# Re-staging both ends of layer 0: start-up statistics and weight transposes, the last chunk's normalise and q/k steps moved into layer 1, and the fallback threshold

A Trainium2 kernel in raw Bass, reviewed for correctness before it was run.

## The reference

~~~python
import numpy as np
import jax
import jax.numpy as jnp
def _softmax(x, axis=-1):
    return jax.nn.softmax(x, axis=axis)
def _gelu(x):
    return jax.nn.gelu(x, approximate=True)
def _silu(x):
    return jax.nn.silu(x)
def _sigmoid(x):
    return jax.nn.sigmoid(x)
def _layernorm(x, axis=-1, eps=1e-05):
    m = jnp.mean(x, axis=axis, keepdims=True)
    v = jnp.var(x, axis=axis, keepdims=True)
    return (x - m) / jnp.sqrt(v + eps)
def _scatter_add(tgt, idx, src, axis=0):
    return tgt.at[idx].add(src)
def _segment_sum(src, seg, n):
    return jax.ops.segment_sum(src, seg, n)
kernel_name = 'mk_adj_preln_d2_adj_r2_3fe8db'
def setup_inputs(seed: int=0):
    np.random.seed(seed)
    _w = jnp.asarray
    def _rec_inputs():
        import jax
        import jax.numpy as jnp
        _gk = jax.random.key(seed)
        x = -0.0005207 + 1.001 * jax.random.normal(jax.random.fold_in(_gk, 1), (4096, 128), jnp.float32)
        _w = (1.0 + jnp.arange(4096, dtype=jnp.float32)) ** (-0.5)
        _w = _w / _w.mean()
        _pij = jnp.clip(0.000976562 * _w[:, None] * _w[None, :], 0.0, 1.0)
        _a = jax.random.uniform(jax.random.fold_in(_gk, 2), (4096, 4096)) < _pij
        _a = jnp.logical_or(_a, jnp.eye(4096, dtype=bool))
        _af = _a.astype(jnp.float32)
        _af = _af * jax.random.uniform(jax.random.fold_in(_gk, 3), (4096, 4096), jnp.float32, 0.05, 1)
        adj = _af
        return (x, adj)
    x, adj = _rec_inputs()
    def _L0_gnn_setup():
        import jax, jax.numpy as jnp
        import numpy as np
        N, DIM = (8192, 128)
        def _gru_cell(x, h, W_ih, W_hh, b_ih, b_hh):
            gi = x @ W_ih.T + b_ih
            gh = h @ W_hh.T + b_hh
            i_r, i_z, i_n = jnp.split(gi, 3, axis=-1)
            h_r, h_z, h_n = jnp.split(gh, 3, axis=-1)
            r = jax.nn.sigmoid(i_r + h_r)
            z = jax.nn.sigmoid(i_z + h_z)
            n = jnp.tanh(i_n + r * h_n)
            return (1.0 - z) * n + z * h
        key = jax.random.key(seed)
        ks = jax.random.split(key, 8)
        states = jax.random.normal(ks[0], (N, DIM), dtype=jnp.float32)
        adj = jax.random.uniform(ks[1], (N, N), dtype=jnp.float32)
        s = 1.0 / np.sqrt(DIM)
        W_msg = jax.random.uniform(ks[2], (DIM, DIM), minval=-s, maxval=s, dtype=jnp.float32)
        b_msg = jax.random.uniform(ks[3], (DIM,), minval=-s, maxval=s, dtype=jnp.float32)
        W_ih = jax.random.uniform(ks[4], (3 * DIM, DIM), minval=-s, maxval=s, dtype=jnp.float32)
        W_hh = jax.random.uniform(ks[5], (3 * DIM, DIM), minval=-s, maxval=s, dtype=jnp.float32)
        b_ih = jax.random.uniform(ks[6], (3 * DIM,), minval=-s, maxval=s, dtype=jnp.float32)
        b_hh = jax.random.uniform(ks[7], (3 * DIM,), minval=-s, maxval=s, dtype=jnp.float32)
        return {'states': states, 'adj': adj, 'W_msg': W_msg, 'b_msg': b_msg, 'W_ih': W_ih, 'W_hh': W_hh, 'b_ih': b_ih, 'b_hh': b_hh}
    _L0_gnn_all = _L0_gnn_setup()
    _L0_gnn_in = {k: v for k, v in _L0_gnn_all.items() if k in ('W_msg', 'b_msg', 'W_ih', 'W_hh', 'b_ih', 'b_hh')}
    del _L0_gnn_all
    def _L1_gnn_setup():
        import jax, jax.numpy as jnp
        import numpy as np
        N = 4096
        D = 128
        EPS = 1e-07
        NEG = -1000000000.0
        key = jax.random.key(seed)
        kx, ka, kb = jax.random.split(key, 3)
        x = jax.random.normal(kx, (N, D), dtype=jnp.float32)
        adj = jax.random.randint(ka, (N, N), 0, 2).astype(jnp.float32)
        adj = adj.at[jnp.arange(N), jnp.arange(N)].set(1.0)
        beta = jax.random.uniform(kb, (1,), dtype=jnp.float32)
        return {'x': x, 'adj': adj, 'beta': beta}
    _L1_gnn_all = _L1_gnn_setup()
    _L1_gnn_in = {k: v for k, v in _L1_gnn_all.items() if k in ('beta',)}
    del _L1_gnn_all
    return {'x': x, 'adj': adj, 'L0_gnn_W_msg': _L0_gnn_in['W_msg'], 'L0_gnn_b_msg': _L0_gnn_in['b_msg'], 'L0_gnn_W_ih': _L0_gnn_in['W_ih'], 'L0_gnn_W_hh': _L0_gnn_in['W_hh'], 'L0_gnn_b_ih': _L0_gnn_in['b_ih'], 'L0_gnn_b_hh': _L0_gnn_in['b_hh'], 'L1_gnn_beta': _L1_gnn_in['beta']}
def reference(x, adj, L0_gnn_W_msg, L0_gnn_b_msg, L0_gnn_W_ih, L0_gnn_W_hh, L0_gnn_b_ih, L0_gnn_b_hh, L1_gnn_beta):
    import jax
    import jax.numpy as jnp
    def _L0_gnn_ref(states, adj, W_msg, b_msg, W_ih, W_hh, b_ih, b_hh):
        import jax, jax.numpy as jnp
        import numpy as np
        N, DIM = (8192, 128)
        def _gru_cell(x, h, W_ih, W_hh, b_ih, b_hh):
            gi = x @ W_ih.T + b_ih
            gh = h @ W_hh.T + b_hh
            i_r, i_z, i_n = jnp.split(gi, 3, axis=-1)
            h_r, h_z, h_n = jnp.split(gh, 3, axis=-1)
            r = jax.nn.sigmoid(i_r + h_r)
            z = jax.nn.sigmoid(i_z + h_z)
            n = jnp.tanh(i_n + r * h_n)
            return (1.0 - z) * n + z * h
        agg = adj @ states
        msg = jax.nn.relu(agg @ W_msg.T + b_msg)
        return _gru_cell(msg, states, W_ih, W_hh, b_ih, b_hh)
    def _L1_gnn_ref(x, adj, beta):
        import jax, jax.numpy as jnp
        import numpy as np
        N = 4096
        D = 128
        EPS = 1e-07
        NEG = -1000000000.0
        norm2 = jnp.linalg.norm(x, axis=1, keepdims=True)
        cos = beta * (x @ x.T) / (norm2 @ norm2.T + EPS)
        masked = cos + (1.0 - adj) * NEG
        P = jax.nn.softmax(masked, axis=1)
        return P @ x
    h = jnp.maximum(_layernorm(x, axis=-1), 0.0)
    x = x + _L0_gnn_ref(h, adj, L0_gnn_W_msg, L0_gnn_b_msg, L0_gnn_W_ih, L0_gnn_W_hh, L0_gnn_b_ih, L0_gnn_b_hh)
    h = jnp.maximum(_layernorm(x, axis=-1), 0.0)
    x = x + _L1_gnn_ref(h, adj, L1_gnn_beta)
    return x
_drawn_inputs = setup_inputs
def setup_inputs(seed=0):
    import zlib
    import numpy as np
    out = dict(_drawn_inputs(seed))
    spreads = {}
    factors = {'L0_gnn_b_msg': 6.7, 'L0_gnn_b_ih': 2.681, 'L0_gnn_b_hh': 4.664}
    for name, (base, spread) in spreads.items():
        noise = np.random.default_rng([zlib.crc32(name.encode()), seed]).standard_normal(out[name].shape)
        drawn = base * np.exp(spread * noise) if base else spread * noise
        out[name] = jnp.asarray(drawn.astype(out[name].dtype))
    for name, factor in factors.items():
        out[name] = (out[name] * factor).astype(out[name].dtype)
    return out
~~~

## The kernel before

This version passed the check below.

Parts that the change does not touch are left out, as marked.

~~~python
import concourse.bass as bass
from concourse import mybir
from contextlib import ExitStack
def gnn_gru_then_masked_attention(
    nc: bass.Bass,
    x: bass.AP,
    adj: bass.AP,
    W_msg: bass.AP,
    b_msg: bass.AP,
    W_ih: bass.AP,
    W_hh: bass.AP,
    b_ih: bass.AP,
    b_hh: bass.AP,
    beta: bass.AP,
    out: bass.AP,
):
    f32, f16, i32 = mybir.dt.float32, mybir.dt.float16, mybir.dt.int32
    ALU = mybir.AluOpType
    ACT = mybir.ActivationFunctionType
    AX = mybir.AxisListType
    N, D = x.shape
    P = 128
    QD = 32
    G = 16
    NT = N // P
    R = 4
    CH = R * P
    NC = N // CH
    PIECE = 512
    NP = N // PIECE
    KB = PIECE // P
    NK = N // P
    SLOTS = 4
    NPAIR = NK // 2
    NGRP = 4
    NWHOLE, NTURN, NSPLIT = 2, 2, 4
    AHEAD = 3
    NB = 4
    W = 2 * D + 1
    LN_EPS = 1e-5
    EPS = 1e-7
    NORM_INV_MAX = -0.7071
    NEG = 1e9
    H_SCALE = 2.0 ** 8
    A_SCALE = 2.0 ** 10
    Q_SCALE = 2.0 ** 8
    L_SCALE = Q_SCALE * Q_SCALE
    P_LOG_SCALE = 6.931471805599453
# ... lines 49 to 51 left out
    out_v = out.rearrange("(b p j) d -> p b j d", p=P, j=R)
    def tile_cols(ap, j):
        return ap.rearrange("p (i j) -> p j i", j=R)[:, j, :]
    ctx = ExitStack()
    with ctx:
        def sb(name, shape, dt):
            return ctx.enter_context(nc.sbuf_tensor(name, shape, dt))
        def sem(name):
            return ctx.enter_context(nc.semaphore(name))
# ... lines 61 to 135 left out
        ps = ctx.enter_context(nc.psum_tensor("ps", [P, 8, 512], f32))
# ... lines 137 to 228 left out
        ODD = [p for p in range(NPAIR) if not even(p)]
        GATE = 14
# ... lines 231 to 236 left out
        def _(sp):
            def load(c, pc, waits, layer):
# ... lines 239 to 241 left out
                if pc % 2:
                    for a in range(4):
                        sp.dma_start(ring_q[slot][QD * a:QD * (a + 1), :, :],
                                     adj_q[c, pc, a, :, :, :]).then_inc((s_ring1 if layer else s_ring)[slot], 16)
                else:
                    sp.dma_start(ring[:, slot, :, :], adj_v[:, c, :, pc * PIECE:(pc + 1) * PIECE])\
                      .then_inc((s_ring1 if layer else s_ring)[slot], 16)
            def free0(c, pc):
                return [(s_mxd, NP * c + pc + 1)]
# ... lines 251 to 282 left out
        def _(pool):
            seq = [0]
            def link(ins):
                seq[0] += 1
                ins.then_inc(pool_seq, 1)
                pool.wait_ge(pool_seq, seq[0])
            nc.gpsimd.memset(ident[:, :], 0.0).then_inc(s_ident0, 1)
            pool.wait_ge(s_ident0, 1)
            nc.gpsimd.affine_select(out=ident[:, :], in_=ident[:, :], compare_op=ALU.not_equal, fill=1.0,
                                    base=0, pattern=[[-1, P]], channel_multiplier=1).then_inc(s_ident, 1)
            nc.gpsimd.memset(minus_one[:, :], -1.0)
            nc.gpsimd.memset(vals[:, :, 2 * D:2 * D + 1], H_SCALE).then_inc(s_ones, 1)
            def lo(c, p):
                n = nth(c, p)
                b = n_of(p) % NSPLIT
                pool.wait_ge(s_hi, n + 1)
                nc.gpsimd.tensor_tensor(split_lo[:, b, :], turned[:, n_of(p) % NTURN, :, :].rearrange("p j n -> p (j n)"),
                                        split_hi[:, b, :], ALU.subtract).then_inc(s_lo, 1)
            def scale_h0(m):
                pool.wait_ge(s_z0, m + 1)
                pool.wait_ge(s_rs0, min(m, 1) + 1)
                s8 = slice(8 * m, 8 * m + 8)
                nc.gpsimd.tensor_tensor(h0[:, s8, :], h0[:, s8, :], rs[:, s8].unsqueeze(2).broadcast_to([P, 8, D]),
                                        ALU.mult).then_inc(s_h0, 1)
            def stage_h(g):
                pool.wait_ge(s_h0, NGRP)
                nc.gpsimd.tensor_copy(h_st[:, :, :], h0[:, bass.ds(g * R, R), :]).then_inc(s_hst, 1)
            def gate(g, base):
                pool.wait_ge(s_nT, g + 1)
                nc.gpsimd.tensor_tensor(dT[:, :], hT[:, :], nT[:, :], ALU.subtract).then_inc(pool_seq, 1)
                pool.wait_ge(pool_seq, base + 1)
                nc.gpsimd.tensor_tensor(dT[:, :], dT[:, :], zT[:, :], ALU.mult).then_inc(pool_seq, 1)
                pool.wait_ge(pool_seq, base + 2)
                nc.gpsimd.tensor_tensor(dT[:, :], dT[:, :], nT[:, :], ALU.add).then_inc(s_g, 1)
            def h1(g):
                pool.wait_ge(s_rs, g + 1)
                nc.gpsimd.tensor_tensor(h1s[:, :, :], z1[:, :, :], h_scale[:, :].unsqueeze(2).broadcast_to([P, R, D]),
                                        ALU.mult).then_inc(s_h1, 1)
                nc.gpsimd.tensor_tensor(norm_t[:, :], va2[:, 0:R], rs2[:, 0:R], ALU.mult).then_inc(pool_norm, 1)
                pool.wait_ge(pool_norm, 2 * g + 1)
                nc.gpsimd.tensor_tensor(norm_inv[:, bass.ds(g * R, R)], norm_t[:, :], rs2[:, R:2 * R],
                                        ALU.mult).then_inc(pool_norm, 1)
            def vals_lo(g):
                pool.wait_ge(s_vh, g + 1)
                nc.gpsimd.tensor_tensor(vals[:, bass.ds(g * R, R), 0:D], h1s[:, :, :],
                                        vals[:, bass.ds(g * R, R), D:2 * D], ALU.subtract).then_inc(s_vl, 1)
            scale_h0(0)
            for p in ODD:
                lo(0, p)
                if p == 3:
                    for m in range(1, NGRP):
                        scale_h0(m)
            stage_h(0)
            def chunk0(c, older):
                for p in ODD:
                    if p == GATE:
                        gate(c - 1, 2 * (c - 1))
                    lo(c, p)
                    if older and p == 7:
                        h1(c - 2)
                    if older and p == 11:
                        vals_lo(c - 2)
                stage_h(c)
# ... lines 346 to 348 left out
            def hold(i):
                nc.gpsimd.tensor_tensor(idle[:, i:i + 1], ident[:, 0:1], ident[:, 0:1], ALU.mult)
            def mask(c, pc):
                slot = pc % SLOTS
                if pc == 1:
                    pool.wait_ge(s_m, c + 1)
                pool.wait_ge(s_ring1[slot], 64 * (2 * c + 1 + pc // SLOTS))
                hold(pc)
                nc.gpsimd.tensor_scalar(ring[:, slot, :, :], ring[:, slot, :, :], -1.0, NEG * L_SCALE,
                                        ALU.add, ALU.mult).then_inc(pool_mask, 1)
                pool.wait_ge(pool_mask, NP // 2 * c + pc // 2 + 1)
                nc.gpsimd.tensor_tensor(ring_q[slot], ring_q[slot], m_now[:, :].unsqueeze(2)
                                        .broadcast_to([P, G, P]), ALU.subtract).then_inc(s_mq, 1)
            def output(c, first):
                pool.wait_ge(s_den, c + 1)
                nc.gpsimd.tensor_tensor(o_t[:, :, :], sums[:, :, 0:D], sums[:, :, D:2 * D], ALU.add).then_inc(pool_out, 1)
                pool.wait_ge(pool_out, 2 * c + 1)
                nc.gpsimd.tensor_tensor(o_t[:, :, :], o_t[:, :, :], o_den[:, :].unsqueeze(2).broadcast_to([P, R, D]),
                                        ALU.mult).then_inc(pool_out, 1)
                pool.wait_ge(pool_out, 2 * c + 2)
                if not first:
                    pool.wait_ge(s_out, 16 * c)
                hold(NP)
                nc.gpsimd.tensor_tensor(o_st[:, :, :], o_t[:, :, :], xs[:, bass.ds(c * R, R), :], ALU.add).then_inc(s_o, 1)
            h1(NC - 2)
            vals_lo(NC - 2)
            mask(0, 1)
            h1(NC - 1)
            vals_lo(NC - 1)
            for pc in (3, 5, 7):
                mask(0, pc)
            def chunk1(c, first):
                for pc in (1, 3, 5, 7):
                    if pc == 5:
                        output(c - 1, first)
                    mask(c, pc)
            chunk1(1, True)
            with pool.Fori(2, NC) as c:
                chunk1(c, False)
            output(NC - 1, False)
        @block.scalar
        def _(act):
            for part, (b0, b1) in enumerate(((0, 2), (2, NC))):
                act.dma_start(xs[:, R * b0:R * b1, :].rearrange("p (b j) d -> p b (j d)", j=R),
                              x_v[:, b0:b1, :]).then_inc(s_x[part], 16)
            act.dma_start(w_nat[:, 0, :], W_msg).then_inc(s_w, 16)
            act.dma_start(w_nat[:, 1:4, :], W_ih.rearrange("(g e) d -> e g d", g=3)).then_inc(s_w, 16)
            act.dma_start(w_nat[:, 4:7, :], W_hh.rearrange("(g e) d -> e g d", g=3)).then_inc(s_w, 16)
            act.dma_start(b_m[:, :], b_msg.rearrange("(e a) -> e a", a=1)).then_inc(s_b, 16)
            act.dma_start(b_i[:, :], b_ih.rearrange("(g e) -> e g", g=3),
                          allow_slow_non_contiguous=True).then_inc(s_b, 16)
            act.dma_start(b_h[:, :], b_hh.rearrange("(g e) -> e g", g=3),
                          allow_slow_non_contiguous=True).then_inc(s_b, 16)
            act.dma_start(bt[:, :], beta.partition_broadcast(P)).then_inc(s_b, 16)
            act.wait_ge(s_wps, 1)
            nc.scalar.activation(wT[:, 0:4, :], ps[:, 6, :].rearrange("p (g n) -> p g n", g=4),
                                 ACT.Copy).then_inc(s_wsb, 1)
            nc.scalar.activation(wT[:, 4:7, :], ps[:, 7, 0:3 * P].rearrange("p (g n) -> p g n", g=3),
                                 ACT.Copy).then_inc(s_wsb, 1)
            def h_z(m):
                act.wait_ge(s_st, min(m, 1) + 1)
                for t in range(8 * m, 8 * m + 8):
                    last = nc.scalar.activation(h0[:, t, :], xs[:, t, :], ACT.Relu, bias=neg_mean[:, t:t + 1])
                last.then_inc(s_z0, 1)
            def h_hi(m):
                act.wait_ge(s_h0, m + 1)
                nc.scalar.activation(h0_hi[:, 4 * m:4 * m + 4, :], h0[:, 8 * m + 4:8 * m + 8, :], ACT.Copy,
                                     scale=H_SCALE).then_inc(s_h0hi, 1)
            def evacuate(c, p):
                n = nth(c, p)
                if even(p):
                    b = n_of(p) % NWHOLE
                    act.wait_ge(s_t, n + 1)
                    if p >= 4 or not (isinstance(c, int) and c == 0):
                        act.wait_ge(s_agg, NPAIR * c + p - 3)
                    nc.scalar.activation(whole[:, b, :], tile2[p % 2], ACT.Copy,
                                         scale=A_SCALE * H_SCALE).then_inc(s_w32, 1)
                else:
                    t, b = n_of(p) % NTURN, n_of(p) % NSPLIT
                    pair = turned[:, t, :, :].rearrange("p j n -> p (j n)")
                    act.wait_ge(s_tn, n + 1)
                    nc.scalar.activation(pair, pair, ACT.Copy, scale=A_SCALE).then_inc(s_ts, 1)
                    act.wait_ge(s_ts, n + 1)
                    if p >= 10 or not (isinstance(c, int) and c == 0):
                        act.wait_ge(s_agg, NPAIR * c + p - 7)
                    nc.scalar.activation(split_hi[:, b, :], pair, ACT.Copy).then_inc(s_hi, 1)
            def take_agg(g):
                act.wait_ge(s_agg, NPAIR * (g + 1))
                nc.scalar.activation(aggT[:, :], AGG, ACT.Copy, scale=1.0 / (H_SCALE * A_SCALE)).then_inc(s_aggT, 1)
            def take_qk(g):
                act.wait_ge(s_qps, g + 1)
                nc.scalar.activation(q_hi[:, bass.ds(g * CH, CH)], G6, ACT.Copy, scale=Q_SCALE)
                nc.scalar.activation(k_hi[:, bass.ds(g * CH, CH)], G6, ACT.Copy,
                                     scale=k_scale[:, :]).then_inc(s_qk, 1)
            def gru(g, p):
                if p == 4:
                    act.wait_ge(s_hTps, g + 1)
                    nc.scalar.activation(hT[:, :], G5, ACT.Copy).then_inc(s_hT, 1)
                    act.wait_ge(s_mps, g + 1)
                    nc.scalar.activation(msgT[:, :], G7, ACT.Relu, bias=b_m[:, :]).then_inc(s_msg, 1)
# ... lines 449 to 452 left out
                if p == 11:
                    act.wait_ge(s_tT, g + 1)
                    nc.scalar.activation(nT[:, :], tT[:, :], ACT.Tanh, bias=b_i[:, 2:3]).then_inc(s_nT, 1)
            def late(g, p):
                if p == 2:
                    act.wait_ge(s_z1, g + 1)
# ... lines 459 to 461 left out
                if p == 7:
                    take_qk(g)
                if p == 9:
                    act.wait_ge(s_h1, g + 1)
                    nc.scalar.activation(vals[:, bass.ds(g * R, R), D:2 * D], h1s[:, :, :], ACT.Copy).then_inc(s_vh, 1)
            h_z(0)
            for p in range(NPAIR):
                evacuate(0, p)
                if p == 1:
                    h_hi(0)
                if p == 2:
                    for m in range(1, NGRP):
                        h_z(m)
                if p in (4, 6, 8):
                    h_hi(p // 2 - 1)
            evacuate(1, 0)
            evacuate(1, 1)
            act.wait_ge(s_bias, 1)
            take_agg(0)
            def chunk0(c, older, final):
                for p in range(2, NPAIR):
                    evacuate(c, p)
                    gru(c - 1, p)
                    if older:
                        late(c - 2, p)
# ... lines 487 to 494 left out
            def less_one(c, m, r):
# ... lines 496 to 498 left out
                nc.scalar.activation(masks[:, m % 2, r, :], ring[:, pc % SLOTS, r, :], ACT.Identity,
                                     bias=minus_one[:, :]).then_inc(s_ma, 1)
            for p in range(2, NPAIR):
                gru(NC - 1, p)
                late(NC - 2, p)
                if p in (4, 8):
                    for r in range(R):
                        less_one(0, p // 4 - 1, r)
            for p in range(2, NPAIR):
                late(NC - 1, p)
            def probs(c, n):
                U = NK * c + n
                if tile_of(n)[2]:
                    act.wait_ge(s_am, NK // 2 * c + n // 2 + 1)
                else:
                    act.wait_ge(s_s, U + 1)
                if not (isinstance(c, int) and U < NB):
                    act.wait_ge(s_pv, U - NB + 1)
                nc.scalar.activation(p_hi[:, n % NB, :], ps[:, n % NB, :], ACT.Exp,
                                     bias=p_bias[:, :], scale=1.0 / L_SCALE)
                nc.scalar.activation(ps[:, n % NB, :], ps[:, n % NB, :], ACT.Exp,
                                     bias=p_bias[:, :], scale=1.0 / L_SCALE).then_inc(s_p, 1)
            def take_sums(c, first):
                act.wait_ge(s_pv, NK * (c + 1))
                if not first:
                    act.wait_ge(s_o, c)
                for r in (2, 3):
                    nc.scalar.activation(sums[:, r, :], accs[r][:, 0:W], ACT.Copy).then_inc(s_acca, 1)
            def chunk1(c, age, final):
                for n in range(NK):
                    if age and n == 2:
                        take_sums(c - 1, age == 1)
                    probs(c, n)
                    r, m = (n + 1) % 8, (n + 1) // 8 + 1
                    if r < R and (m < NGRP or not final) and not (n < 7 and age == 0):
                        less_one(*((c, m) if m < NGRP else (c + 1, m - NGRP)), r)
            chunk1(0, 0, False)
            chunk1(1, 1, False)
            with act.Fori(2, NC - 1) as c:
                chunk1(c, 2, False)
            chunk1(NC - 1, 2, True)
            take_sums(NC - 1, False)
            act.wait_ge(s_flag, 1)
            with act.If(act.value_load(flag[0:1, 0:1], min_val=0, max_val=1) > 0):
                with act.Fori(0, NC) as c:
                    for n in range(NK):
                        act.wait_ge(s_gl, NK * c + n + 1)
                        nc.scalar.activation(p_hi[:, 0, :], ps[:, 0, :], ACT.Exp, bias=p_bias[:, :], scale=1.0 / L_SCALE)
                        nc.scalar.activation(ps[:, 0, :], ps[:, 0, :], ACT.Exp, bias=p_bias[:, :],
                                             scale=1.0 / L_SCALE).then_inc(s_gp, 1)
        @block.vector
        def _(dve):
# ... lines 551 to 555 left out
            def rsqrt(y, a, t, h, chain):
                chain(nc.vector.tensor_scalar(y.bitcast(i32), a.bitcast(i32), -0.5, float(0x5F3759DF), ALU.mult, ALU.add))
                chain(nc.vector.tensor_scalar(h, a, -0.5, None, ALU.mult))
                for _ in range(3):
                    chain(nc.vector.tensor_tensor(t, y, y, ALU.mult))
                    chain(nc.vector.tensor_tensor(t, t, h, ALU.mult))
                    chain(nc.vector.scalar_tensor_tensor(out=y, in0=t, scalar=1.5, in1=y, op0=ALU.add, op1=ALU.mult))
            def statistics(t0, t1):
                dve.wait_ge(s_x[1] if t0 else s_x[0], 16)
                for t in range(t0, t1):
                    last = nc.vector.bn_stats(stats[:, t, :], xs[:, t, :])
# ... lines 567 to 570 left out
                s8 = slice(t0, t1)
                nc.vector.tensor_scalar(neg_mean[:, s8], mv[:, s8, 0], -1.0, None, ALU.mult).then_inc(s_st, 1)
                link(nc.vector.tensor_scalar(va[:, s8], mv[:, s8, 1], LN_EPS, None, ALU.add))
                rsqrt(rs[:, s8], va[:, s8], nt1[:, s8], nt2[:, s8], link)
                nc.vector.tensor_scalar(rs[:, s8], rs[:, s8], 1.0, None, ALU.mult).then_inc(s_rs0, 1)
            def h_lo(m):
                dve.wait_ge(s_h0hi, m + 1)
                nc.vector.scalar_tensor_tensor(out=h0_lo[:, 4 * m:4 * m + 4, :], in0=h0[:, 8 * m + 4:8 * m + 8, :],
                                               scalar=H_SCALE, in1=h0_hi[:, 4 * m:4 * m + 4, :],
                                               op0=ALU.mult, op1=ALU.subtract).then_inc(s_h0lo, 1)
            def turn(c, p):
                n, pc, j0 = nth(c, p), p // 2, 2 * (p % 2)
                if p % 2 == 0:
# ... lines 584 to 589 left out
            def row_max(c, pc):
                if pc % 2 == 0:
                    dve.wait_ge(s_t, nth(c, 2 * pc + 1) + 1)
                    nc.vector.tensor_reduce(mx[:, pc // 2, bass.ds(c, 1), :].rearrange("p a r -> p (a r)"),
                                            ring[:, pc % SLOTS, :, :], AX.X, ALU.max).then_inc(s_mxd, 1)
                else:
                    nc.vector.tensor_reduce(mxq[:, pc // 2, bass.ds(c * G, G)], ring_q[pc % SLOTS], AX.X,
                                            ALU.max).then_inc(s_mxd, 1)
            LINKS, NORM_LINKS = 3, 12
            def gru(g, stage):
                done = [1 if stage == "x1" else 0]
                def link_g(ins):
                    done[0] += 1
                    ins.then_inc(dve_gru, 1)
                    dve.wait_ge(dve_gru, LINKS * g + done[0])
                def link_n(ins):
# ... lines 606 to 613 left out
                if stage == "x1":
                    x1 = xs[:, bass.ds(g * R, R), :]
                    dve.wait_ge(s_gps, g + 1)
                    nc.vector.tensor_tensor(x1_st[:, :, :], G5.rearrange("p (r d) -> p r d", r=R), x1,
                                            ALU.add).then_inc(s_x1, 1)
                    dve.wait_ge(s_x1, g + 1)
                    nc.vector.tensor_scalar(xs[:, bass.ds(g * R, 2), :], x1_st[:, 0:2, :], 1.0, None, ALU.mult)
                    for r in range(R):
# ... lines 622 to 631 left out
                    if not (isinstance(g, int) and g == 0):
                        dve.wait_ge(pool_norm, 2 * g)
                    nc.vector.tensor_scalar(va2[:, 0:R], mv[:, 0:R, 1], LN_EPS, None, ALU.add)
                if stage == "norm":
# ... lines 636 to 639 left out
                    for r in range(R):
                        last = nc.vector.tensor_scalar(h1n[:, r, :], z1[:, r, :], rs2[:, R + r:R + r + 1], None,
                                                       ALU.mult)
                    last.then_inc(s_h1n, 1)
                if stage == "qk":
                    dve.wait_ge(s_qk, g + 1)
                    cols = bass.ds(g * CH, CH)
                    nc.vector.scalar_tensor_tensor(out=q_lo[:, cols], in0=G6, scalar=Q_SCALE, in1=q_hi[:, cols],
                                                   op0=ALU.mult, op1=ALU.subtract)
                    nc.vector.scalar_tensor_tensor(out=k_lo[:, cols], in0=G6, scalar=k_scale[:, :], in1=k_hi[:, cols],
                                                   op0=ALU.mult, op1=ALU.subtract).then_inc(s_qkl, 1)
            statistics(0, 8)
            turn(0, 2)
            turn(0, 3)
            statistics(8, NT)
            h_lo(0)
            row_max(0, 0)
            row_max(0, 1)
            for m in range(1, NGRP):
                turn(0, 4 * m + 2)
                row_max(0, 2 * m)
                h_lo(m)
                turn(0, 4 * m + 3)
                row_max(0, 2 * m + 1)
            turn(1, 2)
            dve.wait_ge(s_b, 64)
            nc.vector.tensor_tensor(b_rz[:, :], b_i[:, 0:2], b_h[:, 0:2], ALU.add)
            nc.vector.tensor_scalar(k_scale[:, :], bt[:, :], Q_SCALE, None, ALU.mult)
            link(nc.vector.tensor_scalar(bt_neg[:, :], bt[:, :], -1.0, None, ALU.mult))
            link(nc.vector.tensor_tensor(p_bias[:, :], bt[:, :], bt_neg[:, :], ALU.max))
# ... lines 670 to 715 left out
            nc.vector.tensor_scalar(m_now[:, :], m_quad[:, 0, :], 1.0, None, ALU.mult).then_inc(s_m, 1)
            gru(NC - 2, "qk")
            def scale_mask(c, m, r):
                dve.wait_ge(s_ma, NK // 2 * c + KB * m + r + 1)
                last = nc.vector.tensor_scalar(masks[:, m % 2, r, :], masks[:, m % 2, r, :], NEG * L_SCALE,
                                               m_row[:, bass.ds(c * R + r, 1)], ALU.mult, ALU.subtract)
                if r == R - 1:
                    last.then_inc(s_mk, 1)
            for stage in ("t", "x1", "norm", "qk"):
                gru(NC - 1, stage)
                if stage == "t":
                    for r in range(R):
                        scale_mask(0, 0, r)
                    dve.wait_ge(s_nT, NC)
                    link(nc.vector.tensor_tensor(dT[:, :], hT[:, :], nT[:, :], ALU.subtract))
# ... lines 731 to 740 left out
            def add_mask(c, i):
                bank = ps[:, (2 * i + 1) % NB, :]
                dve.wait_ge(s_s, NK * c + 2 * i + 2)
                dve.wait_ge(s_tm, NK // 2 * c + i + 1)
                nc.vector.tensor_tensor(bank, bank, turned_mask[:, i % 4, :], ALU.add).then_inc(s_am, 1)
            def probs_lo(c, n):
                dve.wait_ge(s_p, NK * c + n + 1)
# ... lines 748 to 759 left out
            def chunk1(c, age, final):
                for n in range(NK):
# ... lines 762 to 767 left out
                    if n % 2 and (i < NK // 2 or not final):
                        turn_mask(*((c, i) if i < NK // 2 else (c + 1, i - NK // 2)))
                    r, m = n % 8, n // 8 + 1
                    if r < R and (m < NGRP or not final) and not (m == 1 and age == 0):
                        scale_mask(*((c, m) if m < NGRP else (c + 1, m - NGRP)), r)
                    if n == 19 and not final:
                        nc.vector.tensor_scalar(m_now[:, :], m_quad[:, bass.ds(c + 1, 1), :].rearrange("p a m -> p (a m)"),
                                                1.0, None, ALU.mult).then_inc(s_m, 1)
                    if age and n == 1:
                        invert(c - 1)
                    if age == 0 and n == 14:
                        choose_path()
                take_sums(c, age == 0)
            def choose_path():
                dve.wait_ge(s_vl, NC)
                link(nc.vector.memset(worst[:, :], 0.0))
                link(nc.vector.tensor_reduce(worst[:, 0:1], norm_inv[:, :], AX.X, ALU.max))
                link(nc.vector.transpose(worst_t[:, :], worst[:, :]))
                link(nc.vector.tensor_reduce(worst[:, 0:1], worst_t[:, :], AX.X, ALU.max))
                for a in range(4):
                    last = nc.vector.tensor_scalar(worst_t[0:1, a:a + 1], worst[QD * a:QD * a + 1, 0:1], 1.0, None,
                                                   ALU.mult)
                link(last)
                link(nc.vector.tensor_reduce(worst[0:1, 0:1], worst_t[0:1, 0:4], AX.X, ALU.max))
                nc.vector.tensor_scalar(flag[0:1, :], worst[0:1, 0:1], NORM_INV_MAX, None, ALU.is_gt).then_inc(s_flag, 1)
            for i in range(3):
                turn_mask(0, i)
            add_mask(0, 0)
            probs_lo(0, 0)
            chunk1(0, 0, False)
            with dve.Fori(1, NC - 1) as c:
                chunk1(c, 1, False)
            chunk1(NC - 1, 1, True)
            invert(NC - 1)
            diag, ones, a_row, fac = (t[:, :] for t in (hT, rT, msgT, tT))
            diag = diag.rearrange("p (r n) -> p r n", r=R)
            GEN_LINKS = NP + 3 * NK + 5
            def general(c):
# ... lines 806 to 816 left out
                for pc in range(NP):
# ... lines 818 to 826 left out
                    for j in range(KB):
# ... lines 828 to 831 left out
                        link_c(nc.vector.tensor_tensor(fac, ps[:, 1, :], fac, ALU.mult))
                        nc.vector.tensor_tensor(ps[:, 0, :], ps[:, 0, :], fac, ALU.add).then_inc(s_gl, 1)
                        dve.wait_ge(s_gp, NK * c + n + 1)
                        nc.vector.tensor_tensor(p_lo[:, 0, :], ps[:, 0, :], p_hi[:, 0, :], ALU.subtract).then_inc(s_gpl, 1)
                dve.wait_ge(s_gpv, NK * (c + 1))
                for r in range(R):
# ... lines 838 to 845 left out
                dve.wait_ge(s_out, 16 * (NC + c))
                nc.vector.tensor_tensor(o_st[:, :, :], o_t[:, :, :], xs[:, bass.ds(c * R, R), :], ALU.add).then_inc(s_go, 1)
                assert done[0] == GEN_LINKS, done
            dve.wait_ge(s_flag, 1)
# ... lines 850 to 858 left out
                    general(c)
        @block.tensor
        def _(pe):
            def block_T(dst, src, first=True):
                return nc.tensor.matmul(dst, lhsT=src, rhs=ident[:, :], start=first, stop=True,
                                        is_transpose=True, skip_group_check=True)
            pe.wait_ge(s_w, 48)
            pe.wait_ge(s_ident, 1)
            for i in range(7):
                last = block_T(ps[:, 6 + i // 4, (i % 4) * P:(i % 4 + 1) * P], w_nat[:, i, :])
            last.then_inc(s_wps, 1)
            def transposes(c, p):
                n, pc = nth(c, p), p // 2
                if p % 2 == 0:
                    pe.wait_ge(s_ring[pc % SLOTS], 16 * (2 * c + 1 + pc // SLOTS))
                if p >= 4 or not (isinstance(c, int) and c == 0):
                    pe.wait_ge(s_w32, n - 1)
                for b in range(2):
                    for r in range(R):
                        last = block_T(tile2[p % 2][:, b * CH + r * P:b * CH + (r + 1) * P],
                                       tile_cols(ring[:, pc % SLOTS, r, :], 2 * (p % 2) + b))
                last.then_inc(s_t, 1)
            def aggregate(c, p):
                n, first_chunk = nth(c, p), isinstance(c, int) and c == 0
                if first_chunk and p % 2 == 0:
                    pe.wait_ge(s_h0 if even(p) else s_h0lo, p // 4 + 1)
                pe.wait_ge(s_w32 if even(p) else s_lo, n + 1)
                if p == 0 and not first_chunk:
                    pe.wait_ge(s_aggT, c)
# ... lines 888 to 899 left out
                last.then_inc(s_agg, 1)
            def gru(g, p, older=True):
                if p == 1:
                    pe.wait_ge(s_hst, g + 1)
                    if older:
                        pe.wait_ge(s_x1, g)
                    for r in range(R):
                        last = block_T(tile_cols(G5, r), h_st[:, r, :])
                    last.then_inc(s_hTps, 1)
                if p == 2:
                    pe.wait_ge(s_aggT, g + 1)
                    nc.tensor.matmul(G7, lhsT=wT[:, 0, :], rhs=aggT[:, :], start=True, stop=True).then_inc(s_mps, 1)
                if p == 5:
                    pe.wait_ge(s_msg, g + 1)
# ... lines 914 to 917 left out
                if p == 8:
                    pe.wait_ge(s_rz, g + 1)
                    if older:
                        pe.wait_ge(s_qkl, g)
                    nc.tensor.matmul(G6, lhsT=wT[:, 6, :], rhs=hT[:, :], start=True, stop=True)
                    nc.tensor.matmul(G7, lhsT=wT[:, 3, :], rhs=msgT[:, :], start=True, stop=True).then_inc(s_nps, 1)
                if p == 12:
                    pe.wait_ge(s_g, g + 1)
                    for r in range(R):
                        last = block_T(G5[:, r * P:(r + 1) * P], tile_cols(dT[:, :], r))
                    last.then_inc(s_gps, 1)
            def late(g, p):
                if p == 4:
                    pe.wait_ge(s_h1n, g + 1)
                    for r in range(R):
                        last = block_T(tile_cols(G6, r), h1n[:, r, :])
                    last.then_inc(s_qps, 1)
            def chunk0(c, age, final):
                for p in range(NPAIR):
                    if even((p + 3) % NPAIR) and not (final and p + 3 >= NPAIR):
                        transposes(c if p + 3 < NPAIR else c + 1, (p + 3) % NPAIR)
                    aggregate(c, p)
                    if age >= 1:
                        gru(c - 1, p, older=age >= 2)
                    if age >= 2:
                        late(c - 2, p)
            pe.wait_ge(s_wsb, 2)
            transposes(0, 0)
            transposes(0, 1)
            chunk0(0, 0, False)
            chunk0(1, 1, False)
            with pe.Fori(2, NC - 1) as c:
                chunk0(c, 2, False)
            chunk0(NC - 1, 2, True)
            for p in range(NPAIR):
                gru(NC - 1, p)
                late(NC - 2, p)
            late(NC - 1, 4)
            def logits(c, n):
                pc, j, odd = tile_of(n)
                U = NK * c + n
                if not odd and j == 0:
                    pe.wait_ge(s_mk, NGRP * c + pc // 2 + 1)
                if not (isinstance(c, int) and U < NB):
                    pe.wait_ge(s_pl, U - NB + 1)
                bank = ps[:, n % NB, :]
                if not odd:
                    for r in range(R):
# ... lines 966 to 971 left out
                last.then_inc(s_s, 1)
            def weigh(c, n):
                pc, j, _ = tile_of(n)
                pe.wait_ge(s_pl, NK * c + n + 1)
                for r in range(R):
                    if n == 0 and not (isinstance(c, int) and c == 0):
                        pe.wait_ge(s_accd if r < 2 else s_acca, 2 * c - 1 + r % 2)
                    hi = (tile_cols(p_hi[:, n % NB, :], r), 0)
                    lo = (tile_cols(p_lo[:, n % NB, :], r), D)
# ... lines 981 to 984 left out
                last.then_inc(s_pv, 1)
            def chunk1(c, final):
                for n in range(NK):
                    if n + AHEAD < NK:
                        logits(c, n + AHEAD)
                    elif not final:
                        logits(c + 1, n + AHEAD - NK)
                    weigh(c, n)
            pe.wait_ge(s_qkl, NC)
            pe.wait_ge(s_vl, NC)
            pe.wait_ge(s_ones, 1)
            for n in range(AHEAD):
                logits(0, n)
            chunk1(0, False)
            with pe.Fori(1, NC - 1) as c:
                chunk1(c, False)
            chunk1(NC - 1, True)
            def general(c):
                pe.wait_ge(s_gdiag, c + 1)
                for r in range(R):
                    last = nc.tensor.matmul(tile_cols(ps[:, 2, :], r), lhsT=rT[:, 0:P], rhs=hT[:, r * P:(r + 1) * P],
                                            start=True, stop=True, skip_group_check=True)
                last.then_inc(s_gbc, 1)
# ... lines 1008 to 1035 left out
_INS = ["x", "adj", "L0_gnn_W_msg", "L0_gnn_b_msg", "L0_gnn_W_ih", "L0_gnn_W_hh", "L0_gnn_b_ih", "L0_gnn_b_hh",
        "L1_gnn_beta"]
_OUTS = [((4096, 128), "float32")]
def kernel(**inputs):
# ... lines 1040 to 1045 left out
    for name in _INS:
        a = _np.ascontiguousarray(inputs[name])
        arrays[f"in_{name}_dram"] = a
        args.append(nc.dram_tensor(f"in_{name}_dram", a.shape, _mybir.dt.from_np(a.dtype), kind="ExternalInput").ap())
    for i, (shape, dtype) in enumerate(_OUTS):
        dt = _mybir.dt.from_np(_np.dtype(dtype))
        args.append(nc.dram_tensor(f"out_{i}_dram", shape, dt, kind="ExternalOutput").ap())
# ... lines 1053 to 1056 left out
~~~

## The change

The change shortens the idle stretches at the start of layer 0 and at the hand-over to layer 1. LayerNorm statistics, ReLU, scaling and the hi/lo split now come in smaller groups between adjacency tiles, and the weight transposes move behind the first aggregations. The last chunk's normalise, q/k and value steps run under the first attention tiles, borrowing PSUM bank 0 between logits tiles 4 and 8 because bank 6 is by then an accumulator. The threshold for the general path becomes +0.7071, so that path runs only when some norm is small.

~~~diff
--- before.py
+++ after.py
@@ -38,9 +38,9 @@
     NB = 4
     W = 2 * D + 1
     LN_EPS = 1e-5
     EPS = 1e-7
-    NORM_INV_MAX = -0.7071
+    NORM_INV_MAX = 0.7071
     NEG = 1e9
     H_SCALE = 2.0 ** 8
     A_SCALE = 2.0 ** 10
     Q_SCALE = 2.0 ** 8
@@ -299,9 +299,9 @@
                 nc.gpsimd.tensor_tensor(split_lo[:, b, :], turned[:, n_of(p) % NTURN, :, :].rearrange("p j n -> p (j n)"),
                                         split_hi[:, b, :], ALU.subtract).then_inc(s_lo, 1)
             def scale_h0(m):
                 pool.wait_ge(s_z0, m + 1)
-                pool.wait_ge(s_rs0, min(m, 1) + 1)
+                pool.wait_ge(s_rs0, min(m, 2) + 1)
                 s8 = slice(8 * m, 8 * m + 8)
                 nc.gpsimd.tensor_tensor(h0[:, s8, :], h0[:, s8, :], rs[:, s8].unsqueeze(2).broadcast_to([P, 8, D]),
                                         ALU.mult).then_inc(s_h0, 1)
             def stage_h(g):
@@ -328,11 +328,10 @@
                                         vals[:, bass.ds(g * R, R), D:2 * D], ALU.subtract).then_inc(s_vl, 1)
             scale_h0(0)
             for p in ODD:
                 lo(0, p)
-                if p == 3:
-                    for m in range(1, NGRP):
-                        scale_h0(m)
+                if p % 4 == 3 and p < NPAIR - 1:
+                    scale_h0(p // 4 + 1)
             stage_h(0)
             def chunk0(c, older):
                 for p in ODD:
                     if p == GATE:
@@ -370,14 +369,15 @@
                     pool.wait_ge(s_out, 16 * c)
                 hold(NP)
                 nc.gpsimd.tensor_tensor(o_st[:, :, :], o_t[:, :, :], xs[:, bass.ds(c * R, R), :], ALU.add).then_inc(s_o, 1)
             h1(NC - 2)
+            mask(0, 1)
             vals_lo(NC - 2)
-            mask(0, 1)
+            mask(0, 3)
             h1(NC - 1)
+            mask(0, 5)
             vals_lo(NC - 1)
-            for pc in (3, 5, 7):
-                mask(0, pc)
+            mask(0, 7)
             def chunk1(c, first):
                 for pc in (1, 3, 5, 7):
                     if pc == 5:
                         output(c - 1, first)
@@ -399,15 +399,16 @@
                           allow_slow_non_contiguous=True).then_inc(s_b, 16)
             act.dma_start(b_h[:, :], b_hh.rearrange("(g e) -> e g", g=3),
                           allow_slow_non_contiguous=True).then_inc(s_b, 16)
             act.dma_start(bt[:, :], beta.partition_broadcast(P)).then_inc(s_b, 16)
-            act.wait_ge(s_wps, 1)
-            nc.scalar.activation(wT[:, 0:4, :], ps[:, 6, :].rearrange("p (g n) -> p g n", g=4),
-                                 ACT.Copy).then_inc(s_wsb, 1)
-            nc.scalar.activation(wT[:, 4:7, :], ps[:, 7, 0:3 * P].rearrange("p (g n) -> p g n", g=3),
-                                 ACT.Copy).then_inc(s_wsb, 1)
+            def take_weights():
+                act.wait_ge(s_wps, 1)
+                nc.scalar.activation(wT[:, 0:4, :], ps[:, 6, :].rearrange("p (g n) -> p g n", g=4),
+                                     ACT.Copy).then_inc(s_wsb, 1)
+                nc.scalar.activation(wT[:, 4:7, :], ps[:, 7, 0:3 * P].rearrange("p (g n) -> p g n", g=3),
+                                     ACT.Copy).then_inc(s_wsb, 1)
             def h_z(m):
-                act.wait_ge(s_st, min(m, 1) + 1)
+                act.wait_ge(s_st, min(m, 2) + 1)
                 for t in range(8 * m, 8 * m + 8):
                     last = nc.scalar.activation(h0[:, t, :], xs[:, t, :], ACT.Relu, bias=neg_mean[:, t:t + 1])
                 last.then_inc(s_z0, 1)
             def h_hi(m):
@@ -434,12 +435,12 @@
                     nc.scalar.activation(split_hi[:, b, :], pair, ACT.Copy).then_inc(s_hi, 1)
             def take_agg(g):
                 act.wait_ge(s_agg, NPAIR * (g + 1))
                 nc.scalar.activation(aggT[:, :], AGG, ACT.Copy, scale=1.0 / (H_SCALE * A_SCALE)).then_inc(s_aggT, 1)
-            def take_qk(g):
+            def take_qk(g, bank=G6):
                 act.wait_ge(s_qps, g + 1)
-                nc.scalar.activation(q_hi[:, bass.ds(g * CH, CH)], G6, ACT.Copy, scale=Q_SCALE)
-                nc.scalar.activation(k_hi[:, bass.ds(g * CH, CH)], G6, ACT.Copy,
+                nc.scalar.activation(q_hi[:, bass.ds(g * CH, CH)], bank, ACT.Copy, scale=Q_SCALE)
+                nc.scalar.activation(k_hi[:, bass.ds(g * CH, CH)], bank, ACT.Copy,
                                      scale=k_scale[:, :]).then_inc(s_qk, 1)
             def gru(g, p):
                 if p == 4:
                     act.wait_ge(s_hTps, g + 1)
@@ -468,13 +469,14 @@
             for p in range(NPAIR):
                 evacuate(0, p)
                 if p == 1:
                     h_hi(0)
-                if p == 2:
-                    for m in range(1, NGRP):
-                        h_z(m)
-                if p in (4, 6, 8):
-                    h_hi(p // 2 - 1)
+                if p % 4 == 3 and p < NPAIR - 1:
+                    h_z(p // 4 + 1)
+                if p % 4 == 0 and p:
+                    h_hi(p // 4)
+                if p == 12:
+                    take_weights()
             evacuate(1, 0)
             evacuate(1, 1)
             act.wait_ge(s_bias, 1)
             take_agg(0)
@@ -503,10 +505,8 @@
                 late(NC - 2, p)
                 if p in (4, 8):
                     for r in range(R):
                         less_one(0, p // 4 - 1, r)
-            for p in range(2, NPAIR):
-                late(NC - 1, p)
             def probs(c, n):
                 U = NK * c + n
                 if tile_of(n)[2]:
                     act.wait_ge(s_am, NK // 2 * c + n // 2 + 1)
@@ -527,12 +527,19 @@
             def chunk1(c, age, final):
                 for n in range(NK):
                     if age and n == 2:
                         take_sums(c - 1, age == 1)
-                    probs(c, n)
+                    if age or n:
+                        probs(c, n)
+                    if age == 0 and n == 7:
+                        take_qk(NC - 1, ps[:, 0, :])
+                    if age == 0:
+                        late(NC - 1, n if n == 9 else 0)
                     r, m = (n + 1) % 8, (n + 1) // 8 + 1
                     if r < R and (m < NGRP or not final) and not (n < 7 and age == 0):
                         less_one(*((c, m) if m < NGRP else (c + 1, m - NGRP)), r)
+            probs(0, 0)
+            late(NC - 1, 2)
             chunk1(0, 0, False)
             chunk1(1, 1, False)
             with act.Fori(2, NC - 1) as c:
                 chunk1(c, 2, False)
@@ -595,9 +602,9 @@
                 else:
                     nc.vector.tensor_reduce(mxq[:, pc // 2, bass.ds(c * G, G)], ring_q[pc % SLOTS], AX.X,
                                             ALU.max).then_inc(s_mxd, 1)
             LINKS, NORM_LINKS = 3, 12
-            def gru(g, stage):
+            def gru(g, stage, bank=G6):
                 done = [1 if stage == "x1" else 0]
                 def link_g(ins):
                     done[0] += 1
                     ins.then_inc(dve_gru, 1)
@@ -643,24 +650,26 @@
                     last.then_inc(s_h1n, 1)
                 if stage == "qk":
                     dve.wait_ge(s_qk, g + 1)
                     cols = bass.ds(g * CH, CH)
-                    nc.vector.scalar_tensor_tensor(out=q_lo[:, cols], in0=G6, scalar=Q_SCALE, in1=q_hi[:, cols],
+                    nc.vector.scalar_tensor_tensor(out=q_lo[:, cols], in0=bank, scalar=Q_SCALE, in1=q_hi[:, cols],
                                                    op0=ALU.mult, op1=ALU.subtract)
-                    nc.vector.scalar_tensor_tensor(out=k_lo[:, cols], in0=G6, scalar=k_scale[:, :], in1=k_hi[:, cols],
+                    nc.vector.scalar_tensor_tensor(out=k_lo[:, cols], in0=bank, scalar=k_scale[:, :], in1=k_hi[:, cols],
                                                    op0=ALU.mult, op1=ALU.subtract).then_inc(s_qkl, 1)
             statistics(0, 8)
             turn(0, 2)
             turn(0, 3)
-            statistics(8, NT)
             h_lo(0)
+            statistics(8, 16)
             row_max(0, 0)
             row_max(0, 1)
             for m in range(1, NGRP):
                 turn(0, 4 * m + 2)
+                if m == 1:
+                    statistics(16, NT)
                 row_max(0, 2 * m)
+                turn(0, 4 * m + 3)
                 h_lo(m)
-                turn(0, 4 * m + 3)
                 row_max(0, 2 * m + 1)
             turn(1, 2)
             dve.wait_ge(s_b, 64)
             nc.vector.tensor_tensor(b_rz[:, :], b_i[:, 0:2], b_h[:, 0:2], ALU.add)
@@ -720,9 +729,9 @@
                 last = nc.vector.tensor_scalar(masks[:, m % 2, r, :], masks[:, m % 2, r, :], NEG * L_SCALE,
                                                m_row[:, bass.ds(c * R + r, 1)], ALU.mult, ALU.subtract)
                 if r == R - 1:
                     last.then_inc(s_mk, 1)
-            for stage in ("t", "x1", "norm", "qk"):
+            for stage in ("t", "x1"):
                 gru(NC - 1, stage)
                 if stage == "t":
                     for r in range(R):
                         scale_mask(0, 0, r)
@@ -774,13 +783,15 @@
                         nc.vector.tensor_scalar(m_now[:, :], m_quad[:, bass.ds(c + 1, 1), :].rearrange("p a m -> p (a m)"),
                                                 1.0, None, ALU.mult).then_inc(s_m, 1)
                     if age and n == 1:
                         invert(c - 1)
-                    if age == 0 and n == 14:
+                    if age == 0 and n == 6:
+                        gru(NC - 1, "qk", ps[:, 0, :])
+                    if age == 0 and n == 22:
                         choose_path()
                 take_sums(c, age == 0)
             def choose_path():
-                dve.wait_ge(s_vl, NC)
+                dve.wait_ge(pool_norm, 2 * NC)
                 link(nc.vector.memset(worst[:, :], 0.0))
                 link(nc.vector.tensor_reduce(worst[:, 0:1], norm_inv[:, :], AX.X, ALU.max))
                 link(nc.vector.transpose(worst_t[:, :], worst[:, :]))
                 link(nc.vector.tensor_reduce(worst[:, 0:1], worst_t[:, :], AX.X, ALU.max))
@@ -793,8 +804,9 @@
             for i in range(3):
                 turn_mask(0, i)
             add_mask(0, 0)
             probs_lo(0, 0)
+            gru(NC - 1, "norm")
             chunk1(0, 0, False)
             with dve.Fori(1, NC - 1) as c:
                 chunk1(c, 1, False)
             chunk1(NC - 1, 1, True)
@@ -861,13 +873,13 @@
         def _(pe):
             def block_T(dst, src, first=True):
                 return nc.tensor.matmul(dst, lhsT=src, rhs=ident[:, :], start=first, stop=True,
                                         is_transpose=True, skip_group_check=True)
-            pe.wait_ge(s_w, 48)
-            pe.wait_ge(s_ident, 1)
-            for i in range(7):
-                last = block_T(ps[:, 6 + i // 4, (i % 4) * P:(i % 4 + 1) * P], w_nat[:, i, :])
-            last.then_inc(s_wps, 1)
+            def transpose_weights():
+                pe.wait_ge(s_w, 48)
+                for i in range(7):
+                    last = block_T(ps[:, 6 + i // 4, (i % 4) * P:(i % 4 + 1) * P], w_nat[:, i, :])
+                last.then_inc(s_wps, 1)
             def transposes(c, p):
                 n, pc = nth(c, p), p // 2
                 if p % 2 == 0:
                     pe.wait_ge(s_ring[pc % SLOTS], 16 * (2 * c + 1 + pc // SLOTS))
@@ -925,35 +937,37 @@
                     pe.wait_ge(s_g, g + 1)
                     for r in range(R):
                         last = block_T(G5[:, r * P:(r + 1) * P], tile_cols(dT[:, :], r))
                     last.then_inc(s_gps, 1)
-            def late(g, p):
-                if p == 4:
-                    pe.wait_ge(s_h1n, g + 1)
-                    for r in range(R):
-                        last = block_T(tile_cols(G6, r), h1n[:, r, :])
-                    last.then_inc(s_qps, 1)
+            def normalised(g, bank):
+                pe.wait_ge(s_h1n, g + 1)
+                for r in range(R):
+                    last = block_T(tile_cols(bank, r), h1n[:, r, :])
+                last.then_inc(s_qps, 1)
             def chunk0(c, age, final):
                 for p in range(NPAIR):
                     if even((p + 3) % NPAIR) and not (final and p + 3 >= NPAIR):
                         transposes(c if p + 3 < NPAIR else c + 1, (p + 3) % NPAIR)
                     aggregate(c, p)
+                    if age == 0 and p == 4:
+                        transpose_weights()
                     if age >= 1:
                         gru(c - 1, p, older=age >= 2)
-                    if age >= 2:
-                        late(c - 2, p)
-            pe.wait_ge(s_wsb, 2)
+                    if age >= 2 and p == 4:
+                        normalised(c - 2, G6)
+            pe.wait_ge(s_ident, 1)
             transposes(0, 0)
             transposes(0, 1)
             chunk0(0, 0, False)
+            pe.wait_ge(s_wsb, 2)
             chunk0(1, 1, False)
             with pe.Fori(2, NC - 1) as c:
                 chunk0(c, 2, False)
             chunk0(NC - 1, 2, True)
-            for p in range(NPAIR):
+            for p in range(NPAIR // 2):
                 gru(NC - 1, p)
-                late(NC - 2, p)
-            late(NC - 1, 4)
+            normalised(NC - 2, G6)
+            gru(NC - 1, 8)
             def logits(c, n):
                 pc, j, odd = tile_of(n)
                 U = NK * c + n
                 if not odd and j == 0:
@@ -989,14 +1003,31 @@
                         logits(c, n + AHEAD)
                     elif not final:
                         logits(c + 1, n + AHEAD - NK)
                     weigh(c, n)
+            logits(0, 0)
+            logits(0, 1)
+            gru(NC - 1, 12)
+            logits(0, 2)
+            pe.wait_ge(s_x1, NC)
+            pe.wait_ge(s_vl, NC - 1)
+            pe.wait_ge(s_ones, 1)
+            for n in range(5):
+                logits(0, n + AHEAD)
+                weigh(0, n)
+            normalised(NC - 1, ps[:, 0, :])
+            weigh(0, 5)
+            weigh(0, 6)
             pe.wait_ge(s_qkl, NC)
-            pe.wait_ge(s_vl, NC)
-            pe.wait_ge(s_ones, 1)
-            for n in range(AHEAD):
-                logits(0, n)
-            chunk1(0, False)
+            logits(0, 8)
+            logits(0, 9)
+            weigh(0, 7)
+            logits(0, 10)
+            for n in range(8, NK):
+                if n == 25:
+                    pe.wait_ge(s_vl, NC)
+                logits(*((0, n + AHEAD) if n + AHEAD < NK else (1, n + AHEAD - NK)))
+                weigh(0, n)
             with pe.Fori(1, NC - 1) as c:
                 chunk1(c, False)
             chunk1(NC - 1, True)
             def general(c):
~~~

## The check

The check is the build for the chip, then a run in the instruction-level simulator with its race detector on. The run must end, and the outputs must be finite and agree with the reference within bounds. The ways it can end:

A. it passes
B. a data race: two accesses to the same memory (SBUF, PSUM or DRAM) that nothing orders, a PSUM bank conflict among them
C. a semaphore race: a wait that different increments can meet, or an increment or clear that is not ordered with a wait and can change what the wait sees
D. deadlock or hang: instructions wait on each other for ever, whether the build finds the cycle, the simulator stops, or the run times out
E. NaN or inf turns up in an output or on the way
F. wrong values: finite, but they differ from the reference by more than the check allows
G. a read of memory that was never written or still holds another tile's data, or an access out of bounds
H. the build refuses the kernel: no space, an operand or instruction that the hardware rules do not allow, or a check of the builder such as low-precision accumulation
I. the chip stops the program with an error

## The review, before the run

Some helper bodies are elided. Where the argument leans on one, that is stated.

**Start-up counts.** `statistics` now runs three times: (0,8), (8,16), (16,32). `s_st` and `s_rs0` therefore reach 3, and `min(m, 2) + 1` asks for 1, 2, 3, 3, which matches the 8-tile groups. The second x load covers tiles 8 to 31, so `s_x[1]` serves both later calls.

**Start-up cycles.**
- ACT runs `h_z(1..3)` after p = 3, 7, 11 and `h_hi(1..3)` after p = 4, 8, 12. Pool runs `scale_h0(1..3)` after `lo(0,3)`, `lo(0,7)`, `lo(0,11)`.
- DVE `h_lo(1)` needs `h_hi(1)`, which needs `evacuate(0,4)` (`s_t` 3, `s_agg` 1) and `scale_h0(1)`. That needs `h_z(1)`, fed by `statistics(8, 16)` earlier on DVE.
- `h_z(2)` needs `s_st` 3, published at m = 1, before `h_lo(2)`.
- `row_max(0,4)` needs `transposes(0,9)`, issued before `aggregate(0,6)`. `row_max(0,6)` needs `transposes(0,13)`, issued before `aggregate(0,10)`. Neither waits on a later DVE step.
- Each odd `row_max` still follows both `turn` calls of its piece, so ring slots are not freed early.

**Weights.** `transpose_weights` writes banks 6 and 7 during chunk 0, where no GRU step runs. ACT reads them at p = 12. `pe.wait_ge(s_wsb, 2)` precedes `chunk0(1, 1, False)`, the first user of `wT`, G6 or G7. `s_ident` is now awaited before the first transpose.

**GRU tail on PE.** `normalised(NC - 2, G6)` now follows `gru(NC-1, 5)`. That step cannot be using G6, because in the steady loop G6 already holds q/k from p = 4 until the `s_qkl` wait at p = 8. `gru(NC-1, 8)` waits for `s_qkl` 7, so chunks 0 to 6 of q/k are ready. Logits 0 to 7 of chunk 0 read only key pieces 0 and 1.

**Accumulator banks.** `weigh(0,0)` overwrites banks 4 to 7. `pe.wait_ge(s_x1, NC)` covers DVE's G5 read and its earlier G6/G7 reads. `s_aggT` was awaited at p = 2.

**Values.** `s_vl` 7 covers pieces 0 to 6. The first use of piece 7 is n = 25, guarded by `pe.wait_ge(s_vl, NC)`.

**Bank 0 loan (least trusted).**
- `weigh(0,4)` waits for `s_pl` 5, so ACT and DVE have finished tile 4 in bank 0 before `normalised(NC - 1, ps[:, 0, :])`.
- ACT reads it after `s_qps` 8, DVE after `s_qk` 8, and `logits(0,8)` comes after `s_qkl` 8.
- ACT reaches `take_qk` after `probs(0,7)`, which needs `s_am` 4 and `s_pv` 4. Both are available before DVE stops for q/k at n = 6.
- This holds if tile 9's `add_mask` falls after n = 6. The prologue order `add_mask(0, 0)`, `probs_lo(0, 0)` implies mask i goes just before `probs_lo` of 2i, which puts tile 9 at n = 7. Were it at n = 6, the engines would hang.
- A second dependence on elided code: `scale_mask(0,1,·)` must sit under stage "t" or "x1", the two stages kept.

**Pool order.**
- `mask(0,1)` feeds DVE's first `turn_mask` calls before `h1(NC-1)` waits for the norm stage.
- `mask(0,5)` needs slot 1 back, freed by `turn_mask(0,3)` at n = 1. `mask(0,7)` follows `vals_lo(NC-1)`, released at ACT n = 9.
- DVE rewrites `m_now` at n = 19 only after `turn_mask(0,12)`, which needs `mask(0,7)`.
- `pool_mask` and `s_mq` keep their 1 to 4 order.
- `h1s` is overwritten only after `vals_lo(NC-2)`, which waited for ACT's read.

**Path choice.** `pool_norm` gains two per `h1`, so 16 means every `norm_inv` column is written. Norms near 8 give about 0.125, below 0.7071, so the fast result stays. The old negative threshold always took the general path. With norms above 1.414, EPS of 1e-7 is lost in rounding, and the fast path carries the same hi/lo splits and row-maximum shift.

**Aliasing.** Total SBUF use looks tight, so elided views may share storage. Layer-0 bulk buffers are dead before `logits(0,0)` in PE order.

Chances: A 0.71, B 0.07, C 0.02, D 0.10, E 0.01, F 0.05, G 0.02, H 0.01, I 0.01.

Forecast: A

## The result

The version passed the check.

## Why

The check passed, so the schedule closed and the values agreed. What follows is the ordering behind that. The slips named were not run.

**Bank 0 loan.**
- In PE order: `weigh(0, 4)`, `normalised(NC - 1, ps[:, 0, :])`, `weigh(0, 5)`, `weigh(0, 6)`, `pe.wait_ge(s_qkl, NC)`, `logits(0, 8)`.
- `weigh(0, 4)` waits for `s_pl` 5, which comes after ACT's and DVE's last use of tile 4 in that bank. `logits(0, 7)` waits only for `s_pl` 4, so `normalised` placed before `weigh(0, 4)` could overwrite tile 4 while it was still being read.
- ACT reads the loan after `s_qps` 8, DVE after `s_qk` 8, and PE writes tile 8 after `s_qkl` 8. With `logits(0, 8)` just ahead of that wait, only `s_pl` counts (5 of its own, 7 from `weigh(0, 6)`) would guard the bank; they do not cover the q/k reads, which would race with the write.

**DVE at n = 6.** PE issues `logits(0, 9)` after its `s_qkl` wait. Were DVE's `add_mask(0, 4)`, which waits for `s_s` 10, ahead of `gru(NC - 1, "qk", ...)`, then DVE would wait for tile 9 while PE waited for that q/k step. The loop body that places it is left out; the pass rules out a hang there.

**Pool against DVE.** On Pool, `mask(0, 1)` comes before `h1(NC - 1)`. On DVE, the three `turn_mask` calls come before `gru(NC - 1, "norm")`. `h1(NC - 1)` waits for `s_rs` 8, which that norm stage has to supply. With `h1(NC - 1)` first on Pool, DVE would wait for the mask behind it and Pool for the norm stage behind the turn: a hang.

**Accumulators.** `pe.wait_ge(s_x1, NC)` stands before `weigh(0, 0)`, the first write of the four accumulators. It covers DVE's read of G5 for the last chunk. `weigh(0, 0)` also waits for `s_pl` 1, which by its name and place comes from `probs_lo(0, 0)`, after DVE's own `dve.wait_ge(s_x1, g + 1)`; the printed wait then states an order that `s_pl` already gives.

**Values.** `s_vl` 7 admits pieces 0 to 6, and `pe.wait_ge(s_vl, NC)` at n = 25 admits piece 7. ACT writes the high half at n = 9, and Pool then runs `vals_lo(NC - 1)`.

**Start-up.** Three `statistics` calls bring `s_st` and `s_rs0` to 3, and `min(m, 2) + 1` never asks for more. Had the waits asked for `m + 1`, the call with m = 3 would want 4 and never return. The weight transposes use banks 6 and 7 while no GRU step runs, and `pe.wait_ge(s_wsb, 2)` precedes `chunk0(1, 1, False)`.

**Threshold.** `norm_inv` is a standard deviation over a norm, so it is not negative. With -0.7071, `is_gt` always raised the flag and the general path wrote the output last. The earlier pass therefore says little about the fast path's values. With +0.7071, and norms near 8 giving about 0.125, the fast result should stand, and this pass then tests it. With the flag down, norms are at least 1/0.7071, so a product of two is at least 2, where half an fp32 step is at least 1.19e-7 and EPS of 1e-7 rounds away.

**Not settled.** The flag's value is not printed, so that the general path was skipped is inferred; that path behind the new hand-over is then not run. Whether left-out lines let buffers share storage, and how much time was gained, is not shown.

## On a chip

The pass does not show how accurate the fast path is on silicon: the Trainium skill's page "ScalarE: Activation LUTs" measures the chip's exp up to 165 ULP off, and nothing shown says how the simulator evaluates it. The skill's "PSUM — Partial Sum Buffer" page says two engines on one bank and quadrant at once raise an error, so the bank 0 loan rests on a chip on the same semaphores; no chip run is shown.

## The review in hindsight

The review was right, and the step that decided it was the count around bank 0: `s_pl` 5 before the loan, `s_qps` 8, `s_qk` 8 and `s_qkl` 8 through it, then `logits(0,8)`. It also named things that printed code could not close, among them the stage that holds `scale_mask(0,1,·)` and the place of tile 9's `add_mask`; for the latter it derived n = 7 from the prologue and said what n = 6 would do. That is a fair use of visible lines for a hidden one.

One real gap lies in the numerics. It wrote "The old negative threshold always took the general path" but stopped there. The consequence is that the earlier pass had checked the general path's output, not the fast path's, so the one-character threshold change moved the result, by the estimate of the norms, to a path whose values no run shown had checked. The review argued the fast path's soundness from its splits and row-maximum shift, which is reasonable, but it never said that the passing version gave no support on this point.

## What to carry to other kernels

When a step is moved across a phase boundary and borrows a PSUM bank, write out each engine's order around the loan. Check that the last reader before it and the last reader within it both reach the writer through a counted semaphore, and that no engine waits for a tile queued behind the loan's end before it has done its own part of the loan. When a threshold that picks between two paths changes sign, ask which path the earlier passing run actually tested.
